# A change to a kernel

A Trainium2 kernel in raw Bass. Each change is traced through the code before it is run; then its result is given, and at the end why.

## The inputs

The reference program's inputs, by name, type and shape:

~~~text
x: float32 [8, 256, 1024]
itok_B_0_2: int32 [8]
itok_B_0_23: int32 [8]
L0_cond_W: float32 [1024, 1024]
L0_cond_lora_A: float32 [5, 1024, 32]
L0_cond_lora_B_w: float32 [1024, 32]
L1_cond_W: float32 [1024, 1024]
L1_cond_b: float32 [1024]
L1_cond_lora_As: float32 [32, 1024, 16]
L1_cond_lora_Bs: float32 [32, 16, 1024]
~~~

## The kernel

This version passes the check below. Parts that the changes do not touch are left out, as marked.

~~~python
from contextlib import ExitStack
import concourse.bass as bass
from concourse import mybir
ACT = mybir.ActivationFunctionType
ALU = mybir.AluOpType
BF16 = mybir.dt.bfloat16
F32 = mybir.dt.float32
F32R = mybir.dt.float32r
B, T, D, RA, RB, NL, NS = 8, 256, 1024, 32, 16, 5, 32
S0, S1 = 0.5, 2.0
K = D // 128
H = K // 2
U = RA + RB
NWARM = 7
class Order:
    def __init__(self, names):
        self.names = list(names)
        self.at = {n: i + 1 for i, n in enumerate(self.names)}
        assert len(self.at) == len(self.names)
PIECES = [(0, 256), (256, 512)]
def loads():
    out = []
    for k in range(H):
        out += [("B21", k, 0)] + [("A12", k, p) for p in range(2 if k == 0 else 1)]
    for k in range(H):
        out += [("B11", k, 0), ("A11", k, 0)]
    out.append(("B0", 0, 0))
    for k in range(H):
        out += [(q, k, 0) for q in ("A21", "A22", "B12", "B22")]
    return out
def lora_kernel(nc, xT, w0, w1T, la, lb, las, lbs, bias, i0, i1, out):
    def batch_steps(b):
        if b == 0:
            return ["U", "P1", "P5", "P6", "P2a", "P7", "P2", "P3", "D", "R", "P4"]
        return ["P1", "U", "P5", "P6", "P2a", "P7", "P2", "D", "R", "P3", "P4"]
    pe_names = (
        [("m2", i) for i in range(H)] + [("m1", i) for i in range(H)] + [("GT", 0), ("T",), ("BP", 0)]
        + [("m6", i) for i in range(H)] + [("TT",)] + [(p, i) for p in ("m5", "m7") for i in range(H)] + [("GTa",), ("BP", 1), ("GT", 1)]
        + [("TB", g, c) for c in range(2) for g in range(2)] + [("m3", 0), ("TR", 0), ("TR", 1)]
        + [("m3", i) for i in range(1, H)] + [("m4", i) for i in range(H)]
    )
    for b in range(B):
        pe_names += [(n, b) for n in batch_steps(b) if n != "P2a"]
    pe_at = Order(pe_names).at
    one = lambda q, ks=range(H): [(q, k, k + 1) for k in ks]
    two = lambda q, ks=(0, 2): [(q, k, k + 2) for k in ks]
    h = lambda l: [("H",) + t for t in l]
    l_ = lambda l: [("L",) + t for t in l]
    act_prog, dve_prog = [("TAB",)], [("WM",)]
    act_prog += h([("B21", 0, 1)]) + [("HP", 1)]
    dve_prog += [("HP", 0)] + l_([("B21", 0, 1)]) + [("LP", 0), ("LP", 1)]
    for k in range(1, H):
        act_prog += h([("B21", k, k + 1), ("A12", k, k + 1)])
        if k == H - 1:
            dve_prog += [("I", "B11", 0), ("I", "A11", 0)]
        dve_prog += l_([("B21", k, k + 1), ("A12", k, k + 1)])
    for k in range(H):
        act_prog += h([("B11", k, k + 1), ("A11", k, k + 1)])
        if k + 1 < H:
            dve_prog += [("I", "B11", k + 1), ("I", "A11", k + 1)]
        dve_prog += l_([("B11", k, k + 1), ("A11", k, k + 1)])
    act_prog += [("WH",), ("MZ", 0), ("MZ", 1), ("MZ", 2), ("MZ", 3), ("A1H",), ("WN",)]
    dve_prog += [("WL",)]
    for k in range(H):
        act_prog += h([("S2", k, k + 1), ("T2", k, k + 1)])
        dve_prog += [("I", "A22", k), ("I", "B22", k)] if k < 2 else []
        dve_prog += [("S3", k), ("T1", k), ("S2", k), ("T2", k)]
        if k == 0:
            dve_prog += [("A1L",)]
        dve_prog += [("S4", k), ("T4", k)] + l_([("S2", k, k + 1), ("T2", k, k + 1)])
        if k == 1:
            dve_prog += [("M11", i) for i in range(H)]
            act_prog += [("GTS", 0), ("T0",), ("BC",), ("BT", 0)]
    for k in range(H):
        act_prog += h([("T1", k, k + 1), ("S1", k, k + 1)])
        dve_prog += l_([("T1", k, k + 1), ("S1", k, k + 1)])
    dve_prog += [("T3", k) for k in range(H)] + [("A1D",), ("WS",)]
    for k in range(H):
        act_prog += h([("S3", k, k + 1)]) + ([("T1",)] if k == 0 else []) + h([("T3", k, k + 1)])
        dve_prog += l_([("S3", k, k + 1), ("T3", k, k + 1)])
        if k in (0, 1):
            act_prog += [("U2s", 2 * k), ("U2s", 2 * k + 1)]
    act_prog += h(two("A22")) + [("A1DH",), ("WSH",), ("P5s", 0), ("P5s", 1)] + h([("B22", 0, 2)])
    act_prog += [("P5s", 2), ("P5s", 3)] + h([("B22", 2, 4)])
    dve_prog += l_(two("A22")) + [("A1DL",), ("WSL",)] + l_(two("B22"))
    dve_prog += [("BR", 0), ("TT",), ("TU",), ("TM",)]
    act_prog += h(two("M11")) + [("TMH",), ("B1H",)] + h(two("S4") + two("T4")) + [("BQ", 0, q) for q in (1, 2, 3)]
    dve_prog += l_(two("M11")) + [("TML",), ("B1L",)] + [("M22", i) for i in range(H)] + l_(two("S4") + two("T4"))
    act_prog += h([("M22", 0, 2)]) + [("BT", 1)] + h([("M22", 2, 4)]) + [("GTS", 1)] + [("BQ", 1, q) for q in (1, 2, 3)]
    dve_prog += l_([("M22", 0, 2)]) + [("BR", 1)] + l_([("M22", 2, 4)]) + [("RG", g, c) for c in range(2) for g in range(2)]
    act_prog += [("xH", 0, 0)] + [("GR", j) for j in range(2)] + [("BH",), ("xH", 0, 1), ("aH", 0), ("gH", 0), ("RH", 0)]
    act_prog += [("RC", 0, g) for g in range(4)]
    dve_prog += [("xL", 0, 0), ("M12", 0), ("xL", 0, 1), ("SA", 0, 1), ("aL", 0), ("SA", 0, 3), ("gL", 0), ("BL",)]
    for i in range(H):
        dve_prog += ([("M12", i)] if i > 0 else []) + ([("SA", 0, 2)] if i == 0 else [("SA", 0, 4)] if i == 1 else l_([("V1", i - 2, i - 1)]))
        dve_prog += [("V1", i), ("V3", i)] + ([("RL", 0)] if i == 1 else [])
        act_prog += h([("V1", i, i + 1)])
        act_prog += h([("M21", 0, 1)] if i == 1 else [("M21", 1, 2), ("M21", 2, 3)] if i == 2 else [])
    act_prog += [("SH", 0, 1)] + h([("V3", 0, 2)]) + [("SH", 0, 2)] + h(two("V2")) + h([("V3", 2, 4)])
    dve_prog += l_([("V1", 2, 3)]) + [("SL", 0, 1)] + l_([("V1", 3, 4), ("V3", 0, 2)]) + [("SL", 0, 2)] + l_(two("V2"))
    act_prog += [("SH", 0, 3), ("SH", 0, 4), ("E1", 0)] + h([("M21", 3, 4)]) + [("UH", 0), ("E2", 0)]
    dve_prog += l_([("V3", 2, 4)]) + [("SL", 0, 3), ("SL", 0, 4)] + l_(one("M21")) + [("V4", i) for i in range(H)]
    dve_prog += [("UT", 0), ("UX", 0), ("U2", 0), ("UL", 0)]
    act_prog += h(two("V4")) + [("E3", 0), ("xH", 1, 0), ("xH", 1, 1), ("aH", 1), ("gH", 1)]
    dve_prog += [("C22a", 0)] + l_(two("V4")) + [("UC", 0, g) for g in range(4)] + [("xL", 1, 0), ("xL", 1, 1)]
    dve_prog += [("aL", 1), ("gL", 1), ("C11", 0), ("C22b", 0), ("C12", 0)]
    act_prog += [("SH", 1, 1), ("E4", 0), ("SH", 1, 2), ("SH", 1, 3), ("E1", 1), ("UH", 1), ("SH", 1, 4), ("RH", 1)]
    dve_prog += [("SL", 1, n) for n in range(1, 5)]
    for b in range(1, B):
        more = b + 1 < B
        act_prog += [("E1", b), ("UH", b)] if b > 1 else []
        act_prog += [("RC", b, g) for g in range(4)]
        dve_prog += [("UT", b), ("UX", b), ("U2", b), ("UL", b)] + ([("RL", 1)] if b == 1 else [])
        dve_prog += [("UC", b, g) for g in range(4)]
        if more:
            act_prog += [("aH", b + 1), ("gH", b + 1)]
            act_prog += [("E2", b), ("xH", b + 1, 0)] if b == 1 else [("xH", b + 1, 0), ("E2", b)]
            act_prog.append(("xH", b + 1, 1))
            dve_prog += [("aL", b + 1), ("gL", b + 1), ("xL", b + 1, 0), ("xL", b + 1, 1)]
        else:
            act_prog.append(("E2", b))
        act_prog.append(("E3", b))
        dve_prog += [("C22a", b), ("C11", b), ("C22b", b)]
        if more:
            act_prog += [("SH", b + 1, n) for n in range(1, 5)]
            dve_prog += [("SL", b + 1, n) for n in range(1, 4)]
        act_prog.append(("E4", b))
        dve_prog.append(("C12", b))
        if more:
            act_prog.append(("RH", b + 1))
            dve_prog += [("SL", b + 1, 4), ("RL", b + 1)]
    act_at, dve_at = Order(act_prog).at, Order(dve_prog).at
    H_at = {(n[1], k): v for n, v in act_at.items() if n[0] == "H" for k in range(n[2], n[3])}
    L_at = {(n[1], k): v for n, v in dve_at.items() if n[0] == "L" for k in range(n[2], n[3])}
    H_at["A12", 0], L_at["A12", 0] = act_at["HP", 1], dve_at["LP", 1]
    XBANK, ZBANK, YBANK, DBANK, UBANK = (5, 1), 6, 7, 0, 4
    ctx = ExitStack()
    with ctx:
        sem = lambda n: ctx.enter_context(nc.semaphore(n))
        base = -(-nc.sbuf_base // 64) * 64
        arena = ctx.enter_context(nc.sbuf_tensor("arena", [128, (nc.sbuf_usable_end - base) // 4 - 16], F32))
        def at(name, shape, dt, offset):
            return nc.alloc_sbuf_tensor_at(name, [128] + shape, dt, offset=base + offset)
        oR = {q: 8192 * n for n, q in enumerate(("A11", "B12", "A21", "A22", "B11", "B22", "A12", "B21"))}
        raw = {q: at("r" + q, [H, 512], F32, o) for q, o in oR.items()}
        oS = {s: 65536 + 16384 * n for n, s in enumerate("abcdef")}
        slots = {s: at("s" + s, [2, H, 512], F32R, o) for s, o in oS.items()}
        low = {s: at("low" + s, [H, 512], F32, oS[s] + 8192) for s in "ef"}
        oQ = 65536 + 6 * 16384
        assert base + oQ + 48952 <= nc.sbuf_usable_end - 64
        MM11 = at("MM11", [2, H, 512], F32R, oR["A11"])
        MM21 = at("MM21", [2, H, 512], F32R, oR["A12"])
        SH = at("SH", [4, 2, H, 128], F32R, oS["e"])
        zo = [at(f"zo{n}", [512], F32, oR["A21"] + 2048 * i) for i, n in enumerate(("11", "12", "22", "21"))]
        Rg = at("Rg", [2, D], F32, oR["B11"])
        G = at("G", [K, B * RB], F32, oR["B22"])
        R = at("R", [D], F32R, oR["B22"] + 4096)
        ones = at("ones", [T], F32, oR["B22"] + 4096)
        M11 = at("M11", [H, 512], F32, oQ)
        warm = at("warm", [512], BF16, oQ)
        scrap = at("scrap", [16], F32, oQ + 1024)
        A1 = at("A1", [2, K, B * RB], F32R, oQ + 8192)
        A1d = at("A1d", [2, H, B * RB], F32R, oQ + 16384)
        B1 = at("B1", [2, D], F32R, oQ + 20480)
        gts = at("gts", [D], F32, oQ + 28672)
        rawB1 = at("rawB1", [D], F32, oR["B11"])
        Wall = at("Wall", [2 * K, 96], F32R, oQ + 32768)
        W, Ws, Wn = Wall[:, 0:K, :], Wall[:, K:K + H, :], Wall[:, K + H:2 * K, :]
        rawA1 = at("rawA1", [B, K, RB], F32, oQ + 38912)
        Brep = at("Brep", [D], F32, oQ + 38912)
        Tm = at("Tm", [B, RA], F32, oQ + 43008)
        THL = at("THL", [2, B, RA], F32R, oQ + 44032)
        rawB0 = at("rawB0", [K, RA], F32, oQ + 44032)
        Bh = at("Bh", [512], F32, oQ + 20480)
        t0 = at("t0", [256], F32, oQ + 43008)
        t1 = at("t1", [2, 128], F32, oQ + 30720)
        Tt = at("Tt", [RA], F32, oQ + 48704)
        Bt = at("Bt", [512], F32, oQ + 46080)
        ident = at("ident", [128], F32, oQ + 48128)
        mask = at("mask", [B], F32, oQ + 48640)
        mk = at("mk", [1], F32, oQ + 48832)
        braw = at("braw", [D], F32, oR["B21"])
        bhl = at("bhl", [2, D], F32R, oR["A12"])
        xraw = at("xraw", [K, T], F32, oQ + 8192)
        X1 = at("X1", [2, H, T], F32R, oQ + 16384)
        X2 = [at("X20", [2, H, T], F32R, oQ + 24576), at("X21", [2, H, T], F32R, oQ)]
        slot = at("slot", [K, 128], F32R, oQ + 32768)
        STA = [at(f"STA{i}", [T], F32R, oQ + 36864 + 1536 * i) for i in range(2)]
        STC = [at(f"STC{i}", [128], F32R, oQ + 37888 + 1536 * i) for i in range(2)]
        RC = at("RC", [512], F32R, oQ + 39936)
        Rraw = at("Rraw", [D], F32, oQ + 42496)
        rawA0 = at("rawA0", [K, RA], F32, oQ + 46592)
        tmp = at("tmp", [T], F32, oQ + 47616)
        HOME = {"A12": "b", "B21": "d", "A11": "a", "B11": "c", "S2": "e", "T2": "f", "S3": "a", "T3": "f", "S1": "c",
                "A22": "d", "B22": "e", "T1": "b", "S4": "a", "T4": "b", "M22": "c", "V1": "f", "V2": "b", "V3": "a",
                "V4": "d"}
        FROM = {"S3": "A11", "T3": "B12", "S1": "A21", "T1": "B11", "S4": "A12", "T4": "B21", "M22": "A22", "V3": "A21",
                "V4": "A22"}
        def home(q):
            return {"M11": MM11, "M21": MM21}[q] if q in ("M11", "M21") else slots[HOME[q]]
        def source(q, lo, hi):
            if q in ("S2", "V1"):
                return low["e" if q == "S2" else "f"][:, lo:hi, :]
            if q == "T2":
                return low["f"][:, lo:hi, :]
            if q in ("M11", "V2"):
                return M11[:, lo:hi, :]
            if q == "M21":
                return bank[lo][:, :].unsqueeze(1)
            return raw[FROM.get(q, q)][:, lo:hi, :]
        bank = [ctx.enter_context(nc.psum_tensor(f"bank{i}", [128, 512], F32)) for i in range(8)]
        s_pe, s_act, s_dve = sem("s_pe"), sem("s_act"), sem("s_dve")
        s_pool = sem("s_pool")
        d_w = {l: sem("d_{}_{}_{}".format(*l)) for l in loads()}
        d_A1, d_B1, d_bias, d_one = sem("d_las"), sem("d_lbs"), sem("d_bias"), sem("d_one")
        d_bb = sem("d_bb")
        d_x, d_a0, d_R, d_Rv = sem("d_x"), sem("d_a0"), sem("d_R"), sem("d_Rv")
        d_z = [sem(f"d_z{i}") for i in range(4)]
        d_sum = {(n, k): sem(f"d_{n}_{k}") for n in ("I_A22", "I_B22") for k in range(2, H)}
        d_sum |= {(n, k): sem(f"d_{n}_{k}") for n in ("S1", "U2P5", "V2") for k in range(H)}
        pool_prog = ["id0", "ident", "mk0", "mk1", "mask", "wz", "mka", "mkb", "mkc", "tz"]
        pool_prog += ["slot", "RC", "ones", "v0"]
        pool_prog += [("SA", b, n) for b in range(1, B) for n in (1, 3, 2, 4)]
        pool_at = Order([n for n in pool_prog if n != "v0"]).at
        def x_quarters():
            return (xraw[:, k:k + H, c:c + 128] for c in (0, 128) for k in (0, H))
        block = ctx.enter_context(nc.Block())
        @block.gpsimd
        def _(eng):
            eng.memset(ident[:, :], 0.0).then_inc(s_pool, 1)
            eng.wait_ge(s_pool, pool_at["id0"])
            eng.affine_select(out=ident[:, :], in_=ident[:, :], compare_op=ALU.not_equal, fill=1.0, base=0,
                              pattern=[[-1, 128]], channel_multiplier=1).then_inc(s_pool, 1)
            eng.memset(mask[:, :], S0).then_inc(s_pool, 1)
            eng.wait_ge(s_pool, pool_at["mk0"])
            eng.affine_select(out=mask[:, :], in_=mask[:, :], compare_op=ALU.is_ge, fill=0.0, base=0,
                              pattern=[[-RB, B]], channel_multiplier=1).then_inc(s_pool, 1)
            eng.wait_ge(s_pool, pool_at["mk1"])
            eng.affine_select(out=mask[:, :], in_=mask[:, :], compare_op=ALU.is_ge, fill=0.0, base=RB - 1,
                              pattern=[[RB, B]], channel_multiplier=-1).then_inc(s_pool, 1)
            eng.memset(Ws[:, :, 0:RA].bitcast(F32), 0.0)
            eng.memset(W[:, :, 0:RA].bitcast(F32), 0.0).then_inc(s_pool, 1)
            eng.memset(mk[:, :], -1.0).then_inc(s_pool, 1)
            eng.wait_ge(s_pool, pool_at["mka"])
            eng.affine_select(out=mk[:, :], in_=mk[:, :], compare_op=ALU.is_ge, fill=0.0, base=-(96 + RB),
                              pattern=[[0, 1]], channel_multiplier=1).then_inc(s_pool, 1)
            eng.wait_ge(s_pool, pool_at["mkb"])
            eng.memset(mk[64:96, :], -1.0).then_inc(s_pool, 1)
            eng.wait_ge(s_pool, pool_at["mkc"])
            eng.memset(t0[:, :], 0.0).then_inc(s_pool, 1)
            ia1 = nc.values_load_multi_w_load_instructions(
                i1[0:1, 0:B], engines=(mybir.EngineType.Pool,), min_val=0, max_val=NS - 1)[1]
            for b in range(B):
                eng.dma_start(rawA1[:, b, :, :], las[bass.ds(ia1[b], 1), :, :, :].rearrange(
                    "o p k r -> p (o k) r")).then_inc(d_A1, 16)
            def add(name, k, o, i):
                eng.dma_start(o, i, accum_op=ALU.add).then_inc(d_sum[name, k], 16)
            for k in range(H):
# ... lines 259 to 269 left out
            def load_v(b):
                if b >= 1:
                    eng.wait_ge(s_dve, dve_at["RL", b - 1])
                    eng.wait_ge(s_act, act_at["RC", b - 1, 3])
                for o in (96, 112):
                    eng.dma_start(Rraw[o:o + RB, :], lbs[bass.ds(ia1[b], 1), :, :].rearrange(
                        "o r n -> (o r) n")).then_inc(d_Rv, 16)
            tt = eng.tensor_tensor
            for k in range(H):
                eng.wait_ge(s_act, max(act_at["U2s", k], act_at["P5s", k]))
                add("U2P5", k, raw["A21"][:, k, :], raw["A22"][:, k, :])
            xa1, xa2, xb1, xb2 = x_quarters()
            for op in pool_prog[10:]:
                if op == "slot":
                    eng.wait_ge(s_pe, pe_at["BP", 1])
                    ins = eng.memset(slot[:, :, :].bitcast(F32), 0.0)
                elif op == "RC":
                    eng.wait_ge(s_dve, dve_at["RG", 1, 1])
                    ins = eng.memset(RC[:, :].bitcast(F32), 0.0)
                elif op == "ones":
                    for i in range(2):
                        eng.memset(STC[i][:, :].bitcast(F32), 0.0)
                    ins = eng.memset(ones[:, :], 1.0)
                elif op == "v0":
                    load_v(0)
                    for k in range(H):
                        eng.wait_ge(s_dve, max(dve_at["V3", k], L_at["M11", k]))
                        add("V2", k, M11[:, k, :], raw["A21"][:, k, :])
                    continue
                else:
# ... lines 300 to 302 left out
                    if n == 1:
                        eng.wait_ge(s_dve, dve_at["xL", b, 1])
                        ins = tt(xb2, xb1, xb2, ALU.add)
                    elif n == 3:
# ... lines 307 to 315 left out
        def xhl(b, half, p, k, c):
            return (X1 if half == 0 else X2[b % 2])[:, p, k, c]
        def s_raw(n):
            k, c = {1: (H, 128), 2: (0, 0), 3: (0, 128), 4: (H, 0)}[n]
            return xraw[:, k:k + H, c:c + 128]
        @block.sync
        def _(eng):
            def load(q, k, p):
                if q == "B0":
                    o, i = rawB0[:, :, :], lb
                else:
                    r, c = H * (q in ("A12", "A22", "B21", "B22")), 512 * (q in ("A21", "A22", "B12", "B22"))
                    lo, hi = PIECES[p] if (q, k) == ("A12", 0) else (0, 512)
                    o = raw[q][:, k, lo:hi]
                    i = (w0 if q[0] == "A" else w1T)[128 * (r + k):128 * (r + k + 1), c + lo:c + hi]
                eng.dma_start(o, i).then_inc(d_w[q, k, p], 16)
# ... lines 332 to 335 left out
            def load_a0(b):
                if b >= 1:
                    eng.wait_ge(s_dve, dve_at["aL", b - 1])
                else:
                    eng.wait_ge(s_dve, dve_at["BR", 1])
                eng.dma_start(rawA0[:, :, :], la[bass.ds(ia0[b], 1), :, :, :].rearrange(
                    "o p k r -> p (o k) r")).then_inc(d_a0, 16)
            def load_x(b):
                if b >= 1:
                    eng.wait_ge(s_dve, dve_at["SL", b - 1, 4])
                else:
                    eng.wait_ge(s_pe, pe_at["GTa",])
                eng.dma_start(xraw[:, :, :], xT[b]).then_inc(d_x, 16)
            def load_r(b):
                g, q = divmod(b, 4)
                if b >= 1:
                    eng.wait_ge(s_dve, dve_at["RL", b - 1])
                else:
                    eng.wait_ge(s_dve, dve_at["RG", 1, 1])
                for o in (0, 32, 64):
                    eng.dma_start(Rraw[o:o + 32, :], Rg[32 * q:32 * q + 32, g, :]).then_inc(d_R, 16)
            def store(b, i, j, z):
                c = slice(512 * j, 512 * (j + 1))
                eng.dma_start(out[T * b + 128 * i:T * b + 128 * (i + 1), c], zo[z][:, :]).then_inc(d_z[z], 16)
# ... lines 360 to 370 left out
            for g in range(4):
                for x in range(2):
                    r = 32 * g + RB + x
                    eng.dma_start(RC[r:r + 1, :].bitcast(F32),
                                  bhl[0:1, x, 512 * (g % 2):512 * (g % 2 + 1)].bitcast(F32)).then_inc(d_bb, 16)
            load_a0(1)
            load_x(1)
            for b in range(B):
                if b + 1 < B:
                    load_r(b + 1)
                eng.wait_ge(s_dve, dve_at["C11", b])
                store(b, 0, 0, 0)
                if b + 2 < B:
                    load_a0(b + 2)
                eng.wait_ge(s_dve, dve_at["C22b", b])
                store(b, 1, 1, 2)
                eng.wait_ge(s_dve, dve_at["C12", b])
# ... lines 388 to 395 left out
        def _(eng):
            def copy(o, i, scale=1.0):
                return eng.activation(o, i, ACT.Copy, scale=scale)
            def wait_raw(q, lo, hi):
                for k in range(lo, hi):
                    if q in ("A12", "B21"):
                        eng.wait_ge(d_w[q, k, 0], 16)
                if q in ("A22", "B22"):
                    for k in range(max(lo, 2), hi):
                        eng.wait_ge(d_sum["I_" + q, k], 16)
                if ("I", q, lo) in dve_at:
# ... lines 407 to 416 left out
            def wait_home(q, lo, hi):
                last = {"S3": ("GT", 0), "T1": ("GT", 0), "S1": ("BP", 0), "A22": ("BP", 0), "B22": ("m6", H - 1),
                        "T3": ("m6", H - 1), "S4": ("m7", H - 1), "T4": ("m5", H - 1), "M22": ("GTa",),
                        "V1": ("BP", 1), "V2": ("m4", H - 1), "V3": ("m3", H - 1), "V4": ("m4", H - 1)}
                if q in last:
                    eng.wait_ge(s_pe, pe_at[last[q]])
                elif q == "M11":
                    eng.wait_ge(s_dve, max(L_at["S3", k] for k in range(lo, hi)))
                elif q == "M21":
                    eng.wait_ge(s_dve, max(L_at["S4", k] for k in range(lo, hi)))
                    eng.wait_ge(d_bb, 128)
            for op in act_prog:
# ... lines 429 to 505 left out
                elif k == "BH":
                    eng.wait_ge(d_bias, 16)
                    eng.wait_ge(s_dve, L_at["S4", H - 1])
                    ins = copy(bhl[0:1, 0, :], braw[0:1, :])
                elif k == "RC":
                    _, b, g = op
                    eng.wait_ge(d_Rv, 32 * (b + 1))
                    if b >= 1:
                        eng.wait_ge(s_pe, pe_at["R", b - 1])
                    else:
                        eng.wait_ge(s_pool, pool_at["RC"])
                    ins = copy(RC[32 * g:32 * g + RB, :], Rraw[96:96 + RB, 512 * (g % 2):512 * (g % 2 + 1)])
                elif k == "RH":
                    b = op[1]
                    eng.wait_ge(d_R, 48 * (b + 1))
                    eng.wait_ge(d_Rv, 32 * (b + 1))
                    if b >= 1:
                        eng.wait_ge(s_pe, pe_at["P4", b - 1])
                    else:
                        eng.wait_ge(d_one, 128)
                    ins = copy(R[:, :], Rraw[:, :])
                elif k == "xH":
                    _, b, h = op
                    eng.wait_ge(d_x, 16 * (b + 1))
                    if b == 0:
                        eng.wait_ge(s_pe, pe_at[("TR", 1) if h else ("TB", 1, 1)])
                    elif h == 0:
                        eng.wait_ge(s_pe, max(pe_at["P1", b - 1], pe_at["U", b - 1]))
                    elif b == 1:
                        eng.wait_ge(s_dve, dve_at["V4", H - 1])
                    else:
                        eng.wait_ge(s_pe, pe_at["P4", b - 2])
                    ins = copy(xhl(b, h, 0, slice(0, H), slice(0, T)), xraw[:, H * h:H * (h + 1), :])
                elif k == "aH":
# ... lines 540 to 552 left out
                elif k == "SH":
# ... lines 554 to 557 left out
                    else:
                        eng.wait_ge(s_pool, pool_at["SA", b, n])
                        eng.wait_ge(s_pe, pe_at[{1: "P5", 2: "P6", 3: "P7", 4: "P3"}[n], b - 1])
                    ins = copy(SH[:, n - 1, 0, :, :], s_raw(n))
                elif k == "UH":
                    b = op[1]
                    eng.wait_ge(s_pe, pe_at["U", b])
                    if b >= 2:
                        eng.wait_ge(s_pe, pe_at["P4", b - 2])
                    ins = copy(STA[b % 2][:, :], bank[UBANK][:, 0:T])
                elif k in ("E1", "E2", "E3", "E4"):
                    b = op[1]
                    z = int(k[1]) - 1
                    eng.wait_ge(s_pe, pe_at[("P1", "P6", "P7", "P4")[z], b])
                    if b >= 1:
                        eng.wait_ge(d_z[z], 16 * b)
# ... lines 574 to 578 left out
        def _(eng):
            def rest(o, i, h):
                return eng.tensor_tensor(o, i, h.bitcast(F32), ALU.subtract)
            for op in dve_prog:
                k = op[0]
# ... lines 584 to 622 left out
                elif k == "S4":
                    i = op[1]
                    eng.wait_ge(s_dve, max(dve_at["S2", i], L_at["A12", i]))
                    ins = eng.tensor_tensor(raw["A12"][:, i, :], raw["A12"][:, i, :], low["e"][:, i, :], ALU.subtract)
                elif k == "T1":
# ... lines 628 to 631 left out
                elif k == "T2":
                    i = op[1]
                    eng.wait_ge(s_dve, max(dve_at["T1", i], dve_at["I", "B22", min(i, 1)]))
                    if i > 1:
                        eng.wait_ge(d_sum["I_B22", i], 16)
                    ins = eng.tensor_tensor(low["f"][:, i, :], raw["B22"][:, i, :], raw["B11"][:, i, :], ALU.subtract)
                elif k == "T3":
                    i = op[1]
                    eng.wait_ge(s_dve, max(dve_at["T1", i], dve_at["I", "B22", min(i, 1)]))
                    if i > 1:
                        eng.wait_ge(d_sum["I_B22", i], 16)
                    ins = eng.tensor_tensor(raw["B12"][:, i, :], raw["B22"][:, i, :], raw["B12"][:, i, :], ALU.subtract)
                elif k == "T4":
                    i = op[1]
                    eng.wait_ge(s_dve, max(dve_at["T2", i], L_at["B21", i]))
                    ins = eng.tensor_tensor(raw["B21"][:, i, :], raw["B21"][:, i, :], low["f"][:, i, :], ALU.subtract)
                elif k in ("M11", "M12", "M22"):
# ... lines 649 to 719 left out
                elif k == "RG":
# ... lines 721 to 723 left out
                    ins = eng.tensor_tensor(Rg[:, g, 512 * c:512 * (c + 1)], bank[4 + 2 * g + c][:, :],
                                            Brep[:, 512 * c:512 * (c + 1)], ALU.add)
                elif k == "RL":
                    eng.wait_ge(s_act, act_at["RH", op[1]])
                    eng.wait_ge(s_pool, pool_at["mkc"])
                    ins = eng.scalar_tensor_tensor(out=R[64:128, :], in0=R[64:128, :].bitcast(F32), scalar=mk[64:128, 0:1],
                                                   in1=Rraw[64:128, :], op0=ALU.mult, op1=ALU.add)
                elif k == "BL":
                    eng.wait_ge(s_act, act_at["BH",])
                    ins = rest(bhl[0:1, 1, :], braw[0:1, :], bhl[0:1, 0, :])
                elif k == "xL":
                    _, b, h = op
                    eng.wait_ge(s_act, act_at["xH", b, h])
                    a = slice(0, H), slice(0, T)
                    ins = rest(xhl(b, h, 1, *a), xraw[:, H * h:H * (h + 1), :], xhl(b, h, 0, *a))
                elif k == "SA":
                    n = op[2]
                    xa1, xa2, xb1, xb2 = x_quarters()
                    eng.wait_ge(s_dve, dve_at[{1: ("xL", 0, 1), 3: ("SA", 0, 1), 2: ("SA", 0, 3), 4: ("SA", 0, 2)}[n]])
                    o, i0_, i1_, f = {1: (xb2, xb1, xb2, ALU.add), 3: (xb1, xa1, xb1, ALU.subtract),
                                      2: (xa1, xb2, xa1, ALU.subtract), 4: (xa2, xa2, xa1, ALU.subtract)}[n]
                    ins = eng.tensor_tensor(o, i0_, i1_, f)
                elif k == "SL":
                    _, b, n = op
                    eng.wait_ge(s_act, act_at["SH", b, n])
                    ins = rest(SH[:, n - 1, 1, :, :], s_raw(n), SH[:, n - 1, 0, :, :])
                elif k == "aL":
                    eng.wait_ge(s_act, act_at["aH", op[1]])
                    ins = rest(slot[:, :, RA:2 * RA], rawA0[:, :, :], slot[:, :, 0:RA])
                elif k == "gL":
                    b = op[1]
                    eng.wait_ge(s_act, act_at["gH", b])
# ... lines 756 to 762 left out
                elif k == "U2":
                    b = op[1]
                    eng.wait_ge(s_dve, dve_at["UT", b])
                    ins = eng.tensor_copy(STA[b % 2][64:96, :], bank[UBANK][0:RA, 0:T])
                elif k == "UL":
                    b = op[1]
                    eng.wait_ge(s_dve, dve_at["UX", b])
                    ins = eng.tensor_tensor(STA[b % 2][32:64, :], bank[UBANK][32:64, 0:T], tmp[0:RA, :], ALU.add)
                elif k == "UC":
# ... lines 772 to 776 left out
                    ins = eng.tensor_tensor(STC[b % 2][32 * g:32 * g + RB, :], bank[UBANK][64:64 + RB, t],
                                            tmp[96:96 + RB, t], ALU.add)
                elif k in ("C11", "C22a", "C22b", "C12"):
                    b = op[1]
                    z, bk, n = {"C11": (0, ZBANK, "R"), "C22a": (2, YBANK, "P5"), "C22b": (2, DBANK, "R"),
                                "C12": (1, YBANK, "P3" if b else "R")}[k]
                    eng.wait_ge(s_pe, pe_at[n, b])
                    if k == "C22b":
                        eng.wait_ge(s_dve, dve_at["C22a", b])
                    else:
                        eng.wait_ge(s_act, act_at[("E1", "E2", "E3")[z], b])
                    ins = eng.tensor_tensor(zo[z][:, :], bank[bk][:, :], zo[z][:, :], ALU.add)
                ins.then_inc(s_dve, 1)
        @block.tensor
        def _(eng):
            mm = eng.matmul
            signals = []
            def done(ins, *name):
                signals.append(name)
                ins.then_inc(s_pe, 1)
            eng.wait_ge(s_dve, dve_at["WM",])
# ... lines 798 to 800 left out
            def up_pass(m, half, q, last):
                for y in range(2):
                    lo = 96 * (8 * half + m) + RA * (1 - y)
                    n = 2 * RA if last else 3 * RA
                    ins = mm(bank[5][0:n, :], wflat[:, lo:lo + n], q[:, y, m % H, :], start=(m == 0 and y == 0),
                             stop=(m == K - 1 and y == 1), skip_group_check=True)
                return ins
            cols = lambda i: slice(128 * i, 128 * (i + 1))
            PASSES = ((0, 0), (0, 1), (1, 0))
# ... lines 810 to 837 left out
            def by_columns(name, first, a, b, banks, start):
                sa, sb = home(a), home(b)
                for i in range(H):
                    first(i)
                    for n, (x, y) in enumerate(PASSES):
                        for k in range(H):
                            if i == 0 and n == 0:
                                eng.wait_ge(s_act, max(H_at[a, k], H_at[b, k]))
                            elif i == 0 and n == 1:
                                eng.wait_ge(s_dve, L_at[b, k])
# ... lines 848 to 876 left out
                ins = eng.transpose(bank[6][:, 128 * y:128 * (y + 1)], t0[:, 128 * y:128 * (y + 1)], ident[:, :])
            done(ins, "TT")
            by_rows("m5", [(s_act, act_at[n]) for n in (("GTS", 0), ("BT", 0), ("T1",), ("MZ", 3))], "S1", "T1", H, True)
            by_rows("m7", [(s_act, act_at["U2s", i]) for i in range(H)], "S3", "T3", 0, False)
            def second_gt(halves):
                for m0 in halves:
                    for n, (x, y) in enumerate(PASSES):
                        for m in range(m0, m0 + H):
                            w, q = (A1[:, x, m, :], slots["c"]) if m < H else (A1d[:, x, m - H, :], slots["d"])
                            ins = mm(bank[7][:, :], w, q[:, y, m % H, :], start=(n == 0 and m == 0),
                                     stop=(n == 2 and m == K - 1), skip_group_check=True)
                return ins
            eng.wait_ge(s_act, act_at["P5s", 3])
            eng.wait_ge(s_dve, L_at["S1", H - 1])
            done(second_gt([0]), "GTa")
            eng.wait_ge(s_dve, max(dve_at["WSL",], L_at["B22", H - 1]))
            eng.wait_ge(s_act, act_at["P5s", 1])
            eng.wait_ge(s_act, act_at["WN",])
            for m in range(K):
                ins = up_pass(m, 1, slots["e"] if m < H else slots["f"], m == K - 1)
            done(ins, "BP", 1)
            eng.wait_ge(s_act, act_at["A1DH",])
            eng.wait_ge(s_dve, max(dve_at["A1DL",], L_at["A22", H - 1]))
            done(second_gt([H]), "GT", 1)
            eng.wait_ge(s_dve, max(dve_at["TML",], dve_at["B1L",]))
            for c in range(2):
                if c == 0:
                    eng.wait_ge(s_act, max(act_at["P5s", 0], act_at["P5s", 2]))
                else:
                    eng.wait_ge(s_dve, dve_at["BR", 1])
                    eng.wait_ge(s_act, act_at["GTS", 1])
                for n, (x, y) in enumerate(((0, 1), (1, 0), (0, 0))):
                    for g in range(2):
                        r = slice(64 * g, 64 * (g + 1))
                        ins = mm(bank[4 + 2 * g + c][:, :], THL[r, x, 4 * g:4 * g + 4, :].rearrange("p b r -> p (b r)"),
                                 B1[r, y, 512 * c:512 * (c + 1)], start=(n == 0), stop=(n == 2))
                        if n == 2:
                            done(ins, "TB", g, c)
            def transposes():
                eng.wait_ge(s_act, act_at["GTS", 1])
                for j in range(2):
                    eng.wait_ge(s_dve, dve_at["RG", 1, j])
                    for n in range(4):
                        i = 4 * j + n
                        ins = eng.transpose(bank[6 + j][:, 128 * n:128 * (n + 1)], gts[:, 128 * i:128 * (i + 1)], ident[:, :])
                    done(ins, "TR", j)
            def third(i):
                if i == 1:
                    transposes()
                eng.wait_ge(s_dve, dve_at["RG", *divmod(i, 2)])
                if i >= 2:
                    eng.wait_ge(s_act, act_at["GR", i - 2])
            by_columns("m3", third, "S4", "B22", H, True)
            by_columns("m4", lambda i: eng.wait_ge(s_dve, dve_at["M22", i]), "A22", "T4", 0, False)
            TA, TB_ = slice(0, 128), slice(128, 256)
            def low_rank(b):
                eng.wait_ge(s_dve, dve_at["xL", b, 1])
                eng.wait_ge(s_dve, dve_at["gL", b])
                if b == 0:
                    eng.wait_ge(s_dve, dve_at["M12", UBANK - H])
                else:
                    eng.wait_ge(s_dve, dve_at["UC", b - 1, 3])
                for k in range(K):
                    x = (X1 if k < H else X2[b % 2])[:, :, k % H, :]
                    ins = mm(bank[UBANK][:, :], slot[:, k, :], x, start=(k == 0), stop=(k == K - 1))
                done(ins, "U", b)
            def product(bk, x, m, start, lead=None, stop=True, passes=range(3)):
                for n in passes:
                    px, pm = ((1, 0), (0, 1), (0, 0))[n]
                    for k in range(H):
                        if lead is not None:
                            lead(n, k)
                        ins = mm(bk[:, :], x(px, k), m(pm, k), start=(start and n == 0 and k == 0),
                                 stop=(stop and n == 2 and k == H - 1), skip_group_check=True)
                return ins
            def delta(bk, b, tok, j, start=False):
                c = slice(512 * j, 512 * (j + 1))
                return mm(bk[:, :], STA[b % 2][:, tok], R[:, c], start=start, stop=True, skip_group_check=True)
            for b in range(B):
                bX, bZ, bY, bD = bank[XBANK[b % 2]], bank[ZBANK], bank[YBANK], bank[DBANK]
                xa1, xb1 = (lambda p, k, t=t: xhl(b, 0, p, k, t) for t in (TA, TB_))
                xa2, xb2 = (lambda p, k, t=t: xhl(b, 1, p, k, t) for t in (TA, TB_))
                s = {n: (lambda p, k, n=n: SH[:, n - 1, p, k, :]) for n in range(1, 5)}
                m_ = lambda q: (lambda p, k: home(q)[:, p, k, :])
                def made(q):
                    if b > 0:
                        return None
                    def lead(p, k):
                        if p == 0:
                            eng.wait_ge(s_act, H_at[q, k])
                        elif p == 1:
                            eng.wait_ge(s_dve, L_at[q, k])
                    return lead
                for step in batch_steps(b):
                    if step == "P1":
                        if b >= 2:
                            eng.wait_ge(s_act, act_at["E4", b - 2])
                        elif b == 0:
                            eng.wait_ge(s_dve, dve_at["M12", XBANK[0] - H])
                        else:
                            eng.wait_ge(s_dve, dve_at["V4", XBANK[1]])
                        if b >= 1:
                            eng.wait_ge(s_dve, dve_at["xL", b, 0])
                        ins = product(bX, xa1, m_("M11"), True, made("M11"))
                    elif step == "P2a":
                        eng.wait_ge(s_dve, dve_at[("C11", b - 1) if b >= 1 else ("M12", ZBANK - H)])
                        product(bZ, xa2, m_("M21"), True, made("M21"), stop=False, passes=(0,))
                        continue
                    elif step == "P2":
                        if b >= 1:
                            eng.wait_ge(s_dve, dve_at["C11", b - 1])
                        product(bZ, xa2, m_("M21"), True, made("M21"), stop=False, passes=(1, 2))
                        eng.wait_ge(s_dve, dve_at["UL", b])
                        eng.wait_ge(s_dve, dve_at["RL", b])
                        ins = delta(bZ, b, TA, 0)
                    elif step == "P6":
                        eng.wait_ge(s_act, act_at["E1", b])
                        eng.wait_ge(s_dve, dve_at["SL", b, 2])
                        ins = product(bX, s[2], m_("V2"), False, made("V2"))
                    elif step == "P5":
                        if b >= 1:
                            eng.wait_ge(s_dve, dve_at["C12", b - 1])
                        else:
                            eng.wait_ge(s_dve, dve_at["M12", YBANK - H])
                        eng.wait_ge(s_dve, dve_at["SL", b, 1])
                        ins = product(bY, s[1], m_("V1"), True, made("V1"))
                    elif step == "P7":
                        eng.wait_ge(s_act, act_at["E2", b])
                        eng.wait_ge(s_dve, dve_at["SL", b, 3])
                        ins = product(bX, s[3], m_("V3"), False, made("V3"))
                    elif step == "D":
                        if b >= 1:
                            eng.wait_ge(s_dve, dve_at["C22b", b - 1])
                        else:
                            eng.wait_ge(s_dve, dve_at["V4", DBANK])
                        ins = delta(bD, b, TB_, 1, start=True)
                    elif step == "U":
                        low_rank(b)
                        continue
                    elif step == "R":
                        eng.wait_ge(s_act, max(act_at["E3", b], act_at["RC", b, 3]))
                        eng.wait_ge(s_dve, max(dve_at["C22a", b], dve_at["UC", b, 3]))
                        if b == 0:
                            eng.wait_ge(d_bb, 128)
                        for g, bk in enumerate((bZ, bY, bX, bD)):
                            r = slice(32 * g, 32 * g + 32)
                            ins = mm(bk[:, :], STC[b % 2][r, :], RC[r, :], start=False, stop=True, skip_group_check=True)
                    elif step == "P3":
                        eng.wait_ge(s_dve, dve_at["C22a", b])
                        eng.wait_ge(s_dve, dve_at["SL", b, 4])
                        product(bY, s[4], m_("M22"), False, made("M22"), stop=False)
                        ins = delta(bY, b, TA, 1)
                    elif step == "P4":
                        eng.wait_ge(s_act, act_at["E3", b])
                        product(bX, xb2, m_("V4"), False, made("V4"), stop=False)
                        ins = delta(bX, b, TB_, 0)
                    done(ins, step, b)
            assert signals == [tuple(n) for n in pe_names]
_INS = ["xT", "w0", "w1T", "la", "lb", "las", "lbs", "bias", "i0", "i1"]
def kernel(**inputs):
    import numpy as np
    import concourse.bacc as bacc
    from concourse.bass_utils import run_bass_kernel_spmd
    g = {n: np.asarray(v) for n, v in inputs.items()}
    c = np.ascontiguousarray
    arrays = {
        "xT": c(g["x"].reshape(B, T, K, 128).transpose(0, 3, 2, 1)),
        "w0": c(g["L0_cond_W"]),
        "w1T": c(g["L1_cond_W"].T),
        "la": c(g["L0_cond_lora_A"].reshape(NL, K, 128, RA).transpose(0, 2, 1, 3)),
        "lb": c(g["L0_cond_lora_B_w"].reshape(K, 128, RA).transpose(1, 0, 2)),
        "las": c(g["L1_cond_lora_As"].reshape(NS, K, 128, RB).transpose(0, 2, 1, 3)),
        "lbs": c(g["L1_cond_lora_Bs"]),
        "bias": c(g["L1_cond_b"].reshape(1, D)),
        "i0": c(g["itok_B_0_2"].reshape(1, B)),
        "i1": c(g["itok_B_0_23"].reshape(1, B)),
    }
    nc = bacc.Bacc("TRN2", target_bir_lowering=False, num_devices=1)
    args = [nc.dram_tensor(n, arrays[n].shape, mybir.dt.from_np(arrays[n].dtype), kind="ExternalInput").ap()
            for n in _INS]
    out = nc.dram_tensor("out", (B * T, D), F32, kind="ExternalOutput").ap()
    lora_kernel(nc, *args, out)
    r = run_bass_kernel_spmd(nc, [arrays], core_ids=[0])
    return r.results[0]["out"].reshape(B, T, D)
~~~

## The check

Each version is built for the chip and then run in the instruction-level simulator with its race detector on. The run must end, and the outputs must be finite and agree with the reference within bounds. A version can fail by a data race, a semaphore race, a deadlock, NaN or inf, wrong values, a read of memory that it has not written, or a refusal by the build. The simulator fills memory that was never written with NaN and refuses most reads of bytes that still belong to an earlier tile. The race detector takes semaphore waits and drains, with what follows from them, as order. Queue order serves between TensorE's matmuls and transposes, except in the row-tile case below; on another engine it does not order a compute instruction's write after an earlier compute instruction's read, whatever the distance. It also counts as data races, when nothing orders them, two engines on one PSUM bank and 32-partition quadrant, reads included; two matmuls from different row tiles of one tiling mode into one bank and quadrant; and two Pool instructions in which different Q7 cores both read or both write the same 16 partitions, the cores being counted from each operand's start partition. A wait on an engine's compute instruction covers its earlier compute instructions. Most reads of SBUF or PSUM bytes last written under another tensor's name are refused, padding included.

## Change 1, to the kernel above

~~~diff
--- before.py
+++ after.py
@@ -32,7 +32,7 @@
     def batch_steps(b):
         if b == 0:
             return ["U", "P1", "P5", "P6", "P2a", "P7", "P2", "P3", "D", "R", "P4"]
-        return ["P1", "U", "P5", "P6", "P2a", "P7", "P2", "D", "R", "P3", "P4"]
+        return ["P1", "U", "P5", "P6", "P2a", "D", "P7", "P2", "R", "P3", "P4"]
     pe_names = (
         [("m2", i) for i in range(H)] + [("m1", i) for i in range(H)] + [("GT", 0), ("T",), ("BP", 0)]
         + [("m6", i) for i in range(H)] + [("TT",)] + [(p, i) for p in ("m5", "m7") for i in range(H)] + [("GTa",), ("BP", 1), ("GT", 1)]
@@ -109,18 +109,22 @@
     for b in range(1, B):
         more = b + 1 < B
         act_prog += [("E1", b), ("UH", b)] if b > 1 else []
-        act_prog += [("RC", b, g) for g in range(4)]
+        act_prog += [("RC", b, g) for g in range(4)] + ([("E2", 1)] if b == 1 else [])
         dve_prog += [("UT", b), ("UX", b), ("U2", b), ("UL", b)] + ([("RL", 1)] if b == 1 else [])
         dve_prog += [("UC", b, g) for g in range(4)]
         if more:
             act_prog += [("aH", b + 1), ("gH", b + 1)]
-            act_prog += [("E2", b), ("xH", b + 1, 0)] if b == 1 else [("xH", b + 1, 0), ("E2", b)]
-            act_prog.append(("xH", b + 1, 1))
-            dve_prog += [("aL", b + 1), ("gL", b + 1), ("xL", b + 1, 0), ("xL", b + 1, 1)]
+            dve_prog += [("aL", b + 1), ("gL", b + 1), ("xL", b + 1, 0)]
+            if b == 1:
+                act_prog += [("xH", 2, 0), ("E3", 1), ("xH", 2, 1)]
+                dve_prog += [("C22a", 1), ("xL", 2, 1)]
+            else:
+                act_prog += [("xH", b + 1, 0), ("E2", b), ("xH", b + 1, 1)]
+                dve_prog.append(("xL", b + 1, 1))
         else:
             act_prog.append(("E2", b))
-        act_prog.append(("E3", b))
-        dve_prog += [("C22a", b), ("C11", b), ("C22b", b)]
+        act_prog += [("E3", b)] if b > 1 else []
+        dve_prog += ([("C22a", b)] if b > 1 else []) + [("C11", b), ("C22b", b)]
         if more:
             act_prog += [("SH", b + 1, n) for n in range(1, 5)]
             dve_prog += [("SL", b + 1, n) for n in range(1, 4)]
@@ -1009,6 +1013,7 @@
                             eng.wait_ge(s_dve, dve_at["C22b", b - 1])
                         else:
                             eng.wait_ge(s_dve, dve_at["V4", DBANK])
+                        eng.wait_ge(s_dve, max(dve_at["UL", b], dve_at["RL", b]))
                         ins = delta(bD, b, TB_, 1, start=True)
                     elif step == "U":
                         low_rank(b)
~~~

### Trace

1. The diff, hunk by hunk.
- Hunk 1: for b ≥ 1 the TensorE step "D" (bank `DBANK` = 0, reads `STA[b % 2]` and `R`) moves from after "P2" to between "P2a" and "P7". The `pe_at` values on `s_pe` shift.
- Hunk 2a: `("E2", 1)` on ScalarE moves up to follow `("RC", 1, 3)`.
- Hunk 2b: for b = 1 ScalarE runs xH(2,0), E3(1), xH(2,1), and VectorE runs xL(2,0), C22a(1), xL(2,1). This touches `zo[1]`, `zo[2]`, banks 1 and 7, `X1`, `X2[0]`, `xraw`.
- Hunk 3: "D" gains a wait on `s_dve` for `max(dve_at["UL", b], dve_at["RL", b])`.

2. Names. `("E2", 1)`, `("E3", 1)` and `("C22a", 1)` each appear once, so `Order` asserts nothing. `pe_names` and the TensorE loop both use `batch_steps`, so `signals` matches. No shape, buffer or operand is new.

3. New orders for b = 1.
- TensorE: P1, U, P5, P6, P2a, D, P7, P2, R, P3, P4.
- ScalarE: SH(1,1), E4(0), SH(1,2), SH(1,3), E1(1), UH(1), SH(1,4), RH(1), RC(1,0..3), E2(1), aH(2), gH(2), xH(2,0), E3(1), xH(2,1), SH(2,1..4), E4(1), RH(2).
- VectorE: SL(1,1..4), UT, UX, U2, UL, RL(1), UC(1,0..3), aL(2), gL(2), xL(2,0), C22a(1), xL(2,1), C11(1), C22b(1), SL(2,1..3), C12(1), SL(2,4), RL(2).

4. Does D(b) see finished `STA` and `R`? P2's waits on "UL" and "RL" no longer precede it. The added wait supplies both. UL(b) waits on UX(b) and follows U2(b), which a VectorE wait on UL covers. RL(b) waits `act_at["RH", b]`. For b = 1, RH(1) follows UH(1) on ScalarE, so the `STA[1]` copy is covered. For b ≥ 2, RL(b) precedes UL(b) and the link from UH(b) runs through UT and UX, whose lines are left out. P2 reads the same tile behind the same two waits, so D holds exactly the waits of that reader. For b = 0 the new wait is already met, since P2(0) precedes D(0).

5. Can D's new wait form a cycle? D(1) needs UL(1), RL(1), C22b(0). SL(1,4) precedes UL(1) and RL(1) and needs SH(1,4), which waits P3(0) and Pool's SA(1,4). RH(1) waits P4(0), `d_R` ≥ 96 and `d_Rv` ≥ 64. `load_r(1)` waits RL(0) and `load_v(1)` waits RL(0) and RC(0,3). C22b(0) waits R(0). All TensorE names here precede D(1). For b = 4: UL(4) needs U(4). RL(4) needs RH(4), after P4(3). C22b(3) needs R(3). UH(4) sits behind E1(4), which needs P1(4). None of these needs P7(b) or later. b = 7 is the same. No cycle closes through D.

6. Bank 0. D(b) has `start=True` and waits C22b(b−1), the printed last reader of that bank. For b = 1, C22b(0) follows V4(0) on VectorE. Between D and R, P7 writes bank 5 or 1 and P2 writes bank 6, so bank 0 keeps its data and its bits. The Trainium skill, "PSUM — Partial Sum Buffer", states that a first matmul clears bits only in the bank holding its output. P2a's open group in bank 6 therefore survives D's start. D uses all 128 rows of `STA`, and its neighbours P2a and P7 are full-row matmuls into other banks. R's write `g = 3` into bank 0 comes later in TensorE queue order, with P7 and P2 now in between. Next writers of D's inputs: RH(b+1) waits P4(b) and UH(b+2) waits P4(b), both after D(b).

7. E2(1) earlier. It waits P6(1) and `d_z[1]` ≥ 16. P6(1) needs E1(1) and SL(1,2), both earlier. Store (0, z = 1) is issued after `wait_ge(s_dve, dve_at["C12", 0])`. Ahead of it on the sync queue stand `load_r(1)`, C11(0), `load_a0(2)` (needs aL(1)) and C22b(0), all before VectorE's b = 1 section. The store lines after C12 are left out. If `load_x(2)` stands before that store, it needs SL(1,4), which is also earlier than E2(1). E2(1) reads bank 1. P7(1) waits E2(1), and P6(1) precedes it by its own wait. E2(1) no longer sits behind aH(2) and gH(2). Those concern `slot` and `rawA0`, not `zo[1]` or bank 1.

8. E3(1) before xH(2,1). E3(1) waits P7(1) and `d_z[2]` ≥ 16. P7(1) needs D(1), E2(1), SL(1,3). Store (0, z = 2) needs C22b(0). Ahead of E3(1), xH(2,0) needs `d_x` ≥ 48 and P1(1), U(1). `load_x(2)` needs SL(1,4). All of these can be met. E3(1) loses the cover of xH(2,1), which waits P4(0) and `d_x`. It still follows RH(1), which waits P4(0), and xH(2,0), which waits the same `d_x` value. xH(2,1) writes `X2[0]` behind `pe_at["P4", 0]`, unchanged.

9. C22a(1) before xL(2,1). It waits P5(1) and E3(1), reads bank 7 and updates `zo[2]`. Is any other engine on bank 7 at that time? P5(1) is complete, and R(1) and P3(1) wait `dve_at["C22a", 1]`. ScalarE's E steps follow P1, P6, P7 and P4, all on `bX`. A cycle test: C22a(1) needs E3(1), hence P7(1), hence D(1), hence UL(1) and RL(1), which precede C22a(1). E3(1) sits behind gH(2). If its left-out lines wait on aL(2) or a UC step, those also precede C22a(1). xL(2,1) waits xH(2,1), which needs nothing from VectorE after C22a(1).

10. Waits that leaned on the old positions.
- R(1) waits `max(C22a, UC(1,3))` on VectorE and `max(E3, RC(1,3))` on ScalarE. It no longer covers xL(2,1) or xH(2,1). R(1), P3(1) and P4(1) read `STC[1]`, `RC`, `SH`, `X2[1]`, `STA[1]`, `R` and the homes of M22 and V4, none of which those two write.
- U(2) waits xL(2,1) directly. P1(2) waits xL(2,0).
- Pool's SA(2,1) waits `dve_at["xL", 2, 1]`, still after xL(2,0).
- P7(1)'s wait on E2(1) no longer covers aH(2), gH(2), xH(2,0). P7 reads `SH` and V3's home, which those do not write.
- P4(1) waits E3(1), still after E2(1).
- C12(1) waits E2(1) and P3(1). C11(1) and C22b(1) wait R(1).
- `load_a0(3)` waits only aL(2) while gH(2) and gL(2) lines are left out. Their order relative to aL(2) and to C11(1), which precedes that load on the sync queue, is unchanged.
- Waits on P7(b), from E3(b) and SH(b+1,3), now cover D(b) as well, which only adds order.

11. Semaphores. Each compute semaphore keeps one incrementing engine in program order, and values come from the rebuilt `Order` tables. DMA counts and their waits are untouched.

12. Weighing. No cycle, no bank overlap and no uncovered read follows from the printed lines. The riskiest new access is D(b) reading `STA[b % 2]` and `R` ahead of P2, closed by `eng.wait_ge(s_dve, max(dve_at["UL", b], dve_at["RL", b]))`. The remaining risk lies in the left-out UT, UX, gH and store lines, as a deadlock or a race. The forecast is a pass.

Verdict before the run: it passes the check (chance of passing: 87 in 100).

### Result

The version passed the check. It also gave the right result on a Trainium2 chip.

## Why change 1 passed

A near version failed with a data race:

~~~text
RaceCondition: Single-core race (core 0)
READ(R_74) without proper synchronization with prior op WRITE(R_74) which is Activation instruction #131, but this READ is only synchronized with Activation instructions through #128.
Prior Instruction I-1035 : ACT Activation wait:S[s_pe]>=51 out=[dt.float32r@R_74_set:[[1024, 128], [1, 1024]]] in=[dt.float32@Rraw_110_set:[[1024, 128], [1, 1024]], 0, 1, 0] func=ActivationFunctionType.Copy  update:S[s_act]++1
[cut]
~~~

From that version to this one:

~~~diff
--- before.py
+++ after.py
@@ -1014,4 +1014,5 @@
                         else:
                             eng.wait_ge(s_dve, dve_at["V4", DBANK])
+                        eng.wait_ge(s_dve, max(dve_at["UL", b], dve_at["RL", b]))
                         ins = delta(bD, b, TB_, 1, start=True)
                     elif step == "U":
~~~

The exposed place is step "D", which reads `STA[b % 2]` and `R` through `delta(bD, b, TB_, 1, start=True)`. It used to follow "P2" and inherited the "UL" and "RL" waits there. For b ≥ 1 it now runs before "P2". The rule comes from the Trainium skill, "Trainium Architecture — The Big Picture": engines run in parallel and synchronize only through semaphores. The added `eng.wait_ge(s_dve, max(dve_at["UL", b], dve_at["RL", b]))` restores the order, and "RL" itself waits on `act_at["RH", op[1]]`.

The near version lacks that line. Its message names the writer I-1035, a ScalarE copy from `Rraw` to `R` behind `s_pe` ≥ 51. `pe_names` holds 41 entries before batch 0 and 10 for batch 0, so 51 is `("P4", 0)` and the writer is RH(1). The reader is cut from the message, but the code fixes it as D(1): "RL" waits on RH(1) itself, P2(1) and the later `delta` steps stand behind P2's "RL" wait, and P7 does not read `R`. ScalarE runs E1(1), UH(1), SH(1,4), RH(1), so #128, three before #131, is likely E1(1), the wait that P6(1) makes. D(1) could then read `R` before or during its rewrite.

The VectorE writes UL(b) and RL(b) would, for b ≥ 1, also be unordered with D(b) without the line. This version also gave the right result on a chip.

The trace in hindsight. Step 4 decided it: it saw that P2's waits no longer precede D, and followed the added wait through RL to RH, the writer in the near version's message.

Step 10 is false in "no longer covers aH(2), gH(2), xH(2,0)". The old order for b = 1 was `[("E2", b), ("xH", b + 1, 0)]`, so E2(1) never covered xH(2,0), and only aH(2) and gH(2) are lost.

Step 4 is false in "D holds exactly the waits of that reader". P2(b) also stands behind P7's wait on E2(b), which follows UH(b) on ScalarE. D(b) now runs before P7, so for b ≥ 2 its order after UH(b) rests on the left-out lines alone.

Steps 4, 7, 9 and 10 rested partly on left-out lines: UT and UX, the store after C12, the banks that the E steps read, and gH and gL. The pass settles those doubts for this version: no deadlock and no race was found.

To carry over. When a step moves earlier in an engine's program, list the waits of the steps it overtakes, and check that each buffer it reads still has a semaphore chain back to its writer on every other engine, first trip included.
